# A change to a kernel

A Trainium2 kernel in raw Bass. Each change is traced through the code before it is run; then its result is given, and at the end why.

## The inputs

From the reference program:

~~~python
kernel_name = 'mk_adaln_attn_ffn_d1_seqx_r4_091a1c'
~~~

The reference program's inputs, by name, type and shape:

~~~text
x: float32 [32, 64, 1024]
itok_B_8_3872: int32 [32]
itok_B_0_15: int32 [32]
L0_cond_log_dt: float32 [64]
L0_cond_C: float32 [64, 64, 2]
L0_cond_log_A_real: float32 [64, 64]
L0_cond_A_imag: float32 [64, 64]
L0_cond_D: float32 [64]
L0_attn_Wq: float32 [1024, 1024]
L0_attn_Wk: float32 [256, 1024]
L0_attn_Wv: float32 [256, 1024]
L0_attn_Wo: float32 [1024, 1024]
L0_cond2_weights: float32 [16, 64, 64]
L0_ffn_W_base: float32 [1024, 1024]
L0_ffn_gate_W: float32 [8, 1024]
L0_ffn_A: float32 [8, 8, 1024]
L0_ffn_B: float32 [8, 1024, 8]
~~~

## The kernel

This version passes the check below. Parts that the changes do not touch are left out, as marked.

~~~python
from contextlib import ExitStack
import concourse.bass as bass
import numpy as np
from concourse import mybir
F32 = mybir.dt.float32
F32R = mybir.dt.float32r
I32 = mybir.dt.int32
U32 = mybir.dt.uint32
ALU = mybir.AluOpType
ACT = mybir.ActivationFunctionType
AX_X = mybir.AxisListType.X
P = 128
NB, S, L = 32, 64, 1024
TOK = NB * S
NJ = L // P
NMODE = 64
HD, NKV, REP = 32, 8, 4
NG = NKV // 4
NQT = NG * REP
NPAIR = NB // 2
NE, RANK = 8, 8
NPROJ = NE + NE * RANK
NBASE = NPROJ + L
JOINT = [(0, 256), (256, 676), (676, NBASE)]
NCOND = 16
SCALING = 2.0
HB = 32
HGRP = 8
NHG = S // HGRP
HALF = P // 2
GP = HGRP // 2
KROW = P - 1 + L
ROUND = 12582912.0
SIN_SCALE = 6.283184
TWO_PI = 2.0 * np.pi
def _short(v, bits):
    m, e = np.frexp(v)
    return float(np.ldexp(np.round(m * 2.0 ** bits), int(e) - bits))
PI_A = 6.28125
PI_B = _short(TWO_PI - PI_A, 11)
PI_C = float(TWO_PI - PI_A - PI_B)
CONSTS = {}
def _layout(*fields):
    at = 0
    for name, n in fields:
        CONSTS[name] = (at, n)
        at += n
    return at
NCONST = _layout(("ident", P), ("cos", S), ("sin", S), ("causal", S), ("pos", NJ), ("step", HB),
                 ("off", 3), ("off_rad", 3), ("half_pi", 1), ("chan", 1), ("iota8", NE))
def constants():
    t = np.zeros((P, NCONST), np.float32)
    def put(name, v):
        at, n = CONSTS[name]
        t[:, at:at + n] = v
# ... lines 56 to 74 left out
    return t
def across(ap, n):
    return ap.unsqueeze(1).to_broadcast([ap.shape[0], n, ap.shape[1]])
def along(ap, n):
    return ap.unsqueeze(2).to_broadcast([ap.shape[0], ap.shape[1], n])
def build(nc, x_conv, x_nat, lens, cond, modes, d_skip,
          w_qk, w_v, w_o, w_cond, w_ffn, w_b, consts, out):
    ctx = ExitStack()
    with ctx:
        def sb(name, shape, dt=F32, stack=ctx):
            return stack.enter_context(nc.sbuf_tensor(name, shape, dt))
        def signal(name):
            return ctx.enter_context(nc.semaphore(name))
        def signals(name, ring):
            return [signal(f"{name}{i}") for i in range(ring)]
        kpad = nc.dram_tensor("kpad", [S, KROW + 1], F32, kind="Internal")
        k_dram = nc.dram_tensor("k_rows", [NG, P, TOK], F32, kind="Internal").ap()
        q_dram = nc.dram_tensor("q_rows", [NB, P, NQT, S], F32, kind="Internal").ap()
        v_dram = nc.dram_tensor("v_rows", [TOK, NKV * HD], F32, kind="Internal").ap()
        x1_dram = nc.dram_tensor("x1_scratch", [TOK, L], F32, kind="Internal").ap()
        ps = ctx.enter_context(nc.psum_tensor("ps", [P, 8, 512], F32))
        cst = sb("cst", [P, NCONST])
        def C(name):
            at, n = CONSTS[name]
            return cst[:, at:at + n]
        s12 = ExitStack()
        y = [sb(f"y_{n}", [P, NJ, NB, S], F32R, s12) for n in ("hi", "lo")]
        WR = 3
        W_FIRST = 6
        wraw = sb("wraw", [P, WR, NJ * P], F32, s12)
        wsp = [sb(f"w12_{n}", [P, WR, NJ * P], F32R, s12) for n in ("hi", "lo")]
        s1 = ExitStack()
        TR = 3
        toep = sb("toep", [P, TR, L + HALF], F32, s1)
        XH, XR = 2, 2
# ... lines 110 to 118 left out
        GC = HGRP * HB
# ... lines 120 to 122 left out
        ltab, rtab = ph[:, 0, :], ph[:, 1, :]
        ksb = sb("ksb", [P, 2, 2, GP * HB], F32, s1)
        s1.close()
        s2 = ExitStack()
        RR = 2
        rot = sb("rot", [P, RR, 512], F32, s2)
        rc = sb("rc", [P, RR, 512], F32, s2)
        SR = 3
        rf = sb("rf", [P, SR, 512], F32, s2)
        q_0 = sb("q_0", [P, 2, NQT, S], F32, s2)
        kc = sb("kc", [P, 2, NG, P], F32, s2)
        VR = 4
        vc = sb("vc", [P, VR, 2, 2, 4 * HD], F32, s2)
        CR = 3
        sc = sb("sc", [P, CR, 1024], F32, s2)
        stat = sb("stat", [P, CR, 3, 16], F32, s2)
        causal = sb("causal", [P, REP, S], F32, s2)
        cidx_i = sb("cidx_i", [P, NB], I32, s2)
        cidx = sb("cidx", [P, NPAIR], U32, s2)
        s2.close()
        s12.close()
        used = {}
        def fill(stack, name, upto):
            n = upto - sum(used.get(stack, []))
            take(stack, name, [P, n])
        def take(stack, name, shape, dt=F32):
            used.setdefault(stack, []).append(int(np.prod(shape[1:])))
            return sb(name, shape, dt, stack)
        Y_END = 2 * NJ * NB * S
        W_PART = WR * NJ * P
        ROPE_AT = Y_END + 3 * W_PART
        Q_AT = ROPE_AT + (2 * RR + SR) * 512
        QTOK = TOK // 4
        y_cols = [p[:].rearrange("p j b s -> p j (b s)") for p in y]
        def wo(part, t):
            return y_cols[part][:, 2 * (t % 4):2 * (t % 4) + 2, t // 4 * QTOK:(t // 4 + 1) * QTOK]
# ... lines 159 to 162 left out
        def wo_raw(t):
            return raw_cols[:, 2 * (t % 4):2 * (t % 4) + 2, t // 4 * QTOK:(t // 4 + 1) * QTOK]
        def ot(part, i):
            return y_cols[part][:, 2 * (i % 2):2 * (i % 2) + 2, 2 * QTOK:3 * QTOK]
        s3 = ExitStack()
        def spare(name, part, j, shape):
            fill(s3, f"before_{name}", (part * NJ + j) * 4 * QTOK + 2 * QTOK)
            return take(s3, name, shape)
# ... lines 171 to 182 left out
        WB_EARLY = 6
        wb_late = [take(s4, f"wb_{t}", [P, 2, NBASE], F32R) for t in range(WB_EARLY, NJ)]
        fill(s4, "rest_of_y_hi", Y_END // 2)
        NH = NE * RANK
# ... lines 187 to 196 left out
        WB_FREE = 4
# ... lines 198 to 215 left out
        st_stg = signals("st_stg", SR)
        ld_w3, ld_q, ld_k = signals("ld_w3", NQT), signals("ld_q", 2), signals("ld_k", 2)
        ld_v, ld_x = signals("ld_v", VR), signals("ld_x", 3)
# ... lines 219 to 221 left out
        a_set, v_set, v_rho, v_ang, v_cs = [signal(n) for n in (
            "a_set", "v_set", "v_rho", "v_ang", "v_cs")]
        g_zero, v_cidx, v_len, v_valid = [signal(n) for n in (
            "g_zero", "v_cidx", "v_len", "v_valid")]
        g_mag, a_mag, v_ph, v_round, a_sin, v_tab = [signal(n) for n in (
            "g_mag", "a_mag", "v_ph", "v_round", "a_sin", "v_tab")]
        pe_k, v_kl, v_ke, v_k = [signal(n) for n in (
            "pe_k", "v_kl", "v_ke", "v_k")]
        pe_conv, v_mask, a_yhi, g_ylo = [signal(n) for n in (
            "pe_conv", "v_mask", "a_yhi", "g_ylo")]
        a_whi, g_wlo, pe_unit = [signal(n) for n in (
            "a_whi", "g_wlo", "pe_unit")]
        pe_v, a_v = signal("pe_v"), signal("a_v")
        pe_m, v_rot, v_rcos, g_rsin, g_rsum = [signal(n) for n in (
            "pe_m", "v_rot", "v_rcos", "g_rsin", "g_rsum")]
        g_zero3, a_w3, v_w3, g_w3 = [signal(n) for n in (
            "g_zero3", "a_w3", "v_w3", "g_w3")]
        pe_s, v_sc, v_max, g_sub, a_exp, v_sum, v_rec, g_prob = [signal(n) for n in (
            "pe_s", "v_sc", "v_max", "g_sub", "a_exp", "v_sum", "v_rec", "g_prob")]
        v_pt, pe_o, a_othi, v_otlo, pe_y, a_pr, g_x1 = [signal(n) for n in (
            "v_pt", "pe_o", "a_othi", "v_otlo", "pe_y", "a_pr", "g_x1")]
        a_p4, g_p4, a_w4, v_w4 = [signal(n) for n in (
            "a_p4", "g_p4", "a_w4", "v_w4")]
        pe_mix, a_xfhi, v_xflo = [signal(n) for n in (
# ... lines 246 to 249 left out
        v_wts, v_base = signal("v_wts"), signal("v_base")
        def bank(n):
            return ps[:, n, :]
        PASSES = ((0, 0), (0, 1), (1, 0))
        names64 = ("dt", "ar", "rho", "rho32", "th", "k", "r", "vr", "v32", "e1", "tanh", "sh", "ch",
                   "cm1", "nr", "ni", "den", "t0", "t1", "t2", "gr", "gi", "cr", "ci")
        def M(name):
            return t64[:, names64.index(name), :]
        LOGDT, LOGA, AIM, CRE, CIM = (prm[:, i, :] for i in range(5))
        def load_parameters(sp):
            for half in (slice(0, NMODE), slice(NMODE, P)):
                sp.dma_start(prm[half, :, :], modes).then_inc(ld_prm, 16)
            sp.dma_start(cst[:], consts).then_inc(ld_cst, 16)
            load_x_conv(sp, 0)
            sp.wait_ge(g_zero, 2)
            sp.dma_start(kpad.ap()[:, 0:P - 1], zeros).then_inc(st_zero, 16)
            skip = d_skip.rearrange("(a g u k) -> k a g u", a=1, u=2, k=GP)
            for k in range(GP):
                sp.dma_start(d_at[k * HB:k * HB + 1, :, :], skip[k], allow_slow_non_contiguous=True).then_inc(ld_d, 16)
            sp.dma_start(len_i[:], lens.partition_broadcast(P)).then_inc(ld_len, 16)
        def decay_rates(act):
            act.wait_ge(ld_prm, 16 * 2)
            act.activation(M("dt"), LOGDT, ACT.Exp).then_inc(a_set, 1)
            act.activation(M("ar"), LOGA, ACT.Exp).then_inc(a_set, 1)
            act.wait_ge(v_rho, 1)
            act.activation(M("e1"), M("rho"), ACT.Exp).then_inc(a_set, 1)
            act.activation(M("tanh"), M("rho"), ACT.Tanh, scale=0.5).then_inc(a_set, 1)
        def magnitudes(act, g):
            for i in range(2):
                act.wait_ge(g_mag, 2 * g + i + 1)
                act.activation(mg[:, i, :], mg[:, i, :], ACT.Exp).then_inc(a_mag, 1)
        def sines(act, g):
            act.wait_ge(v_round, 3 * (g + 1))
            for i in range(3):
                act.activation(rn[:, i, :], rn[:, i, :], ACT.Sin, scale=-SIN_SCALE,
                                          bias=C("off_rad")[:, i:i + 1]).then_inc(a_sin, 1)
        def first_magnitudes_and_sines(act):
            magnitudes(act, 0)
            act.wait_ge(v_ang, 1)
            act.wait_ge(ld_cst, 16)
            act.activation(M("sh"), M("r"), ACT.Sin, scale=0.5).then_inc(a_set, 1)
            act.activation(M("ch"), M("r"), ACT.Sin, scale=0.4999998, bias=C("half_pi")).then_inc(a_set, 1)
            sines(act, 0)
        def exponents(gp, g):
            if 2 * g > 0:
                gp.wait_ge(v_tab, 2 * g)
            hs = slice(g * HGRP, (g + 1) * HGRP)
            for i, r in enumerate(("rho32", "rho")):
                gp.tensor_tensor(mg[:, i, :].rearrange("p (h s) -> p h s", s=HB), along(M(r)[:, hs], HB),
                                            across(C("step"), HGRP), ALU.mult).then_inc(g_mag, 1)
        def first_exponents(gp):
            gp.memset(zeros, 0.0).then_inc(g_zero, 1)
            gp.memset(d_at[:], 0.0).then_inc(g_zero, 1)
            gp.wait_ge(ld_cst, 16)
            gp.wait_ge(v_rho, 1)
            exponents(gp, 0)
        def chain(v, ins):
            ins.then_inc(v_set, 1)
            chain.n += 1
            if chain.n > 0:
                v.wait_ge(v_set, chain.n)
        chain.n = 0
        def phase_rates(v):
            v.wait_ge(a_set, 2)
            chain(v, v.tensor_scalar(M("ar"), M("ar"), -1.0, None, ALU.mult))
            chain(v, v.tensor_tensor(M("rho"), M("ar"), M("dt"), ALU.mult))
            v.tensor_scalar(M("rho32"), M("rho"), float(HB), None, ALU.mult).then_inc(v_rho, 1)
            chain(v, v.tensor_tensor(M("th"), AIM, M("dt"), ALU.mult))
            chain(v, v.tensor_scalar(M("k"), M("th"), 1.0 / TWO_PI, ROUND, ALU.mult, ALU.add))
# ... lines 319 to 324 left out
            chain(v, v.tensor_scalar(M("t1"), M("t0"), ROUND, None, ALU.subtract))
            v.scalar_tensor_tensor(M("v32"), M("vr"), float(HB), M("t1"), ALU.mult, ALU.subtract).then_inc(v_ang, 1)
            v.wait_ge(v_ang, 1)
        def phases(v, g):
            hs = slice(g * HGRP, (g + 1) * HGRP)
            for i, r in enumerate(("v32", "vr")):
                v.tensor_tensor(ph[:, i, :].rearrange("p (h s) -> p h s", s=HB), along(M(r)[:, hs], HB),
                                          across(C("step"), HGRP), ALU.mult).then_inc(v_ph, 1)
            v.wait_ge(v_ph, 5 * g + 2)
            for i, part in enumerate((0, 0, 1)):
                v.tensor_scalar(rn[:, i, :], ph[:, part, :], C("off")[:, i:i + 1], ROUND, ALU.add, ALU.add).then_inc(v_ph, 1)
            v.wait_ge(v_ph, 5 * g + 5)
            for i, part in enumerate((0, 0, 1)):
                v.scalar_tensor_tensor(rn[:, i, :], rn[:, i, :], ROUND, ph[:, part, :],
                                                    ALU.subtract, ALU.subtract).then_inc(v_round, 1)
# ... lines 340 to 367 left out
        def tables(v, g):
            hs = slice(g * HGRP, (g + 1) * HGRP)
            v.wait_ge(a_sin, 3 * (g + 1))
            for i, c in enumerate(("cr", "ci")):
                w = rn[:, i, :].rearrange("p (h s) -> p h s", s=HB)
                chain(v, v.tensor_tensor(w, w, along(M(c)[:, hs], HB), ALU.mult))
            chain(v, v.tensor_tensor(rn[:, 0, :], rn[:, 0, :], rn[:, 1, :], ALU.subtract))
            v.wait_ge(a_mag, 2 * (g + 1))
            if g > 0:
                v.wait_ge(pe_k, g)
            v.tensor_tensor(ltab, rn[:, 0, :], mg[:, 0, :], ALU.mult).then_inc(v_tab, 1)
            v.tensor_tensor(rtab, rn[:, 2, :], mg[:, 1, :], ALU.mult).then_inc(v_tab, 1)
        def kernels_pe(pe, g):
            pe.wait_ge(v_tab, 2 * (g + 1))
            if g > 0:
                pe.wait_ge(v_ke, g)
            for u in range(2):
                cols = slice(u * P, (u + 1) * P)
                for r in range(2):
                    rows = slice(r * HALF, (r + 1) * HALF)
                    mm = pe.matmul(ps[:, 6 + r, cols], ltab[rows, cols], rtab[rows, cols], start=True, stop=True)
            mm.then_inc(pe_k, 1)
        def kernels_out(v, g):
            v.wait_ge(pe_k, g + 1)
# ... lines 392 to 398 left out
            v.wait_ge(v_kl, g + 1)
            v.tensor_tensor(k, k, high, ALU.add).then_inc(v_ke, 1)
            v.wait_ge(v_ke, g + 1)
            k0 = k.rearrange("p u (i b) -> p u i b", b=HB)[:, :, :, 0]
            v.tensor_tensor(k0, k0, along(d_at[:, g, :], GP), ALU.add).then_inc(v_k, 1)
        def store_kernels(sp, g):
            sp.wait_ge(v_k, g + 1)
            heads = kpad.ap()[g * HGRP:(g + 1) * HGRP, P - 1:P - 1 + L].rearrange("(u k) (a b) -> k a u b", u=2, b=HB)
            for k in range(GP):
                sp.dma_start(heads[k], ksb[k * HB:(k + 1) * HB, g % 2, :, k * HB:(k + 1) * HB]).then_inc(st_k[g % 2 * GP + k], 16)
        def head(n, r):
            return n // GP * HGRP + r * GP + n % GP
        def load_x_conv(sp, t):
            if t >= XR:
                sp.wait_ge(pe_conv, (t - XR + 1) * XH)
            halves = x_conv.rearrange("(c q) h n -> q c h n", c=2)
            for r in range(2):
                first = head(t * XH, r)
                sp.dma_start(xc[r * HALF:(r + 1) * HALF, t % XR, :, :, :], halves[:, :, first:first + XH, :]).then_inc(ld_xc[t % XR], 16)
        def load_toeplitz(sp, n):
            if n - TR + 1 > 0:
                sp.wait_ge(pe_conv, n - TR + 1)
            for r in range(2):
                sp.dma_start(toep[r * HALF:(r + 1) * HALF, n % TR, :],
                             bass.AP(kpad, head(n, r) * (KROW + 1) + 0, [[1, HALF], [1, L + HALF]])).then_inc(ld_toep[n % TR], 16)
# ... lines 424 to 442 left out
        def wide(pe, n, c, d, start, stop=False, first=None, end=NJ):
            at = d * P + (1 - c) * HALF
            first = d if first is None else first
            for r in range(2):
                rows = slice(r * HALF, (r + 1) * HALF)
                mm = pe.matmul(ps[:, 2 * (n % 3) + r, first * NB:end * NB], toep[rows, n % TR, at:at + P],
                               xc[rows, n // XH % XR, 1 - c, n % XH, (first - d) * NB:(end - d) * NB],
                               start=start, stop=stop)
            return mm
        def narrow(pe, n, c, d, start, stop=False):
            for half in range(2):
                at = d * P + (1 + half - c) * HALF
                for r in range(2):
                    rows = slice(r * HALF, (r + 1) * HALF)
                    mm = pe.matmul(ps[half * HALF:(half + 1) * HALF, 2 * (n % 3) + r, d * NB:NJ * NB], toep[rows, n % TR, at:at + HALF],
                                   xc[rows, n // XH % XR, 1 - c, n % XH, 0:(NJ - d) * NB],
                                   start=start, stop=stop)
            return mm
        def convolve(pe, n):
            t = n // XH
            pe.wait_ge(ld_xc[t % XR], 16 * 2 * (t // XR + 1))
            if n - 2 > 0:
                pe.wait_ge(v_mask, n - 2)
            pe.wait_ge(ld_toep[n % TR], 16 * 2 * (n // TR + 1))
            if n % 2 == 0:
# ... lines 468 to 473 left out
            else:
# ... lines 475 to 480 left out
                for d in range(1, NJ // 2):
                    for c in range(2):
                        mm = wide(pe, n, c, d, start=False, stop=(d == NJ // 2 - 1 and c == 1))
            mm.then_inc(pe_conv, 1)
        def conv_matmuls(pe):
            kernels_pe(pe, 0)
            for n in range(S // 2):
                convolve(pe, n)
                if n == 0:
                    kernels_pe(pe, 1)
                if n % GP == 3 and n // GP + 2 < NHG:
                    kernels_pe(pe, n // GP + 2)
        def conv_masks(v):
# ... lines 494 to 503 left out
            for n in range(S // 2):
# ... lines 505 to 508 left out
                if n - 1 > 0:
                    v.wait_ge(a_yhi, n - 1)
                if n - 1 > 0:
                    v.wait_ge(g_ylo, n - 1)
                pair = ps[:, 2 * (n % 3):2 * (n % 3) + 2, 0:NJ * NB]
                v.tensor_tensor(ym[:, n % 2, :, :], pair,
                                across(valid[:].rearrange("p j b -> p (j b)"), 2), ALU.mult).then_inc(v_mask, 1)
                if n == 0:
                    kernels_out(v, 1)
# ... lines 518 to 521 left out
        def y_pair(part, n, i):
            return y[part][:, :, :, head(n, i)]
        def ym_pair(n, i):
            return ym[:, n % 2, i, :].rearrange("p (j b) -> p j b", b=NB)
        def conv_hi(act):
            magnitudes(act, 1)
            sines(act, 1)
            for n in range(S // 2):
# ... lines 530 to 535 left out
                if n == W_FIRST + 13:
                    weight_hi(act, 0)
                act.wait_ge(v_mask, n + 1)
                act.activation(y_pair(0, n, 0), ym_pair(n, 0), ACT.Copy)
                act.activation(y_pair(0, n, 1), ym_pair(n, 1), ACT.Copy).then_inc(a_yhi, 1)
        def conv_lo(gp):
            exponents(gp, 1)
            for n in range(S // 2):
                g = n // GP
                if n % GP == 0 and g + 2 < NHG:
                    exponents(gp, g + 2)
                gp.wait_ge(a_yhi, n + 1)
                gp.tensor_tensor(y_pair(1, n, 0), ym_pair(n, 0), y_pair(0, n, 0).bitcast(F32), ALU.subtract)
                gp.tensor_tensor(y_pair(1, n, 1), ym_pair(n, 1), y_pair(0, n, 1).bitcast(F32), ALU.subtract).then_inc(g_ylo, 1)
                if n == W_FIRST + 9:
                    value_weight_lo(gp, 0)
                if n == W_FIRST + 13:
                    value_weight_lo(gp, 1).then_inc(g_wlo, 1)
                if n == W_FIRST + 17:
                    weight_lo(gp, 0)
        NU = NG + NQT
        def w_slot(m):
            return slice(0, 2) if m < 0 else slice((m + 2) % WR, (m + 2) % WR + 1)
        def w_loaded(eng, m):
            s = w_slot(m).start
            eng.wait_ge(ld_w[s], 16 * (2 if m < 0 else (m - 1) // WR + 3 if s == 0 else m // WR + 1))
        def w_users(m):
            return 0 if m <= 0 else 1 if m < WR else m - WR + 2
        def load_weights(sp, m):
            if w_users(m) > 0:
                sp.wait_ge(a_whi, w_users(m))
            if w_users(m) > 0:
                sp.wait_ge(g_wlo, w_users(m))
            s = w_slot(m).start
            sp.dma_start(wraw[:, s, :], w_qk[m]).then_inc(ld_w[s], 16)
        def weight_hi(act, m):
            w_loaded(act, m)
            if w_users(m) > 0:
                act.wait_ge(pe_unit, w_users(m))
            act.activation(wsp[0][:, w_slot(m), :], wraw[:, w_slot(m), :], ACT.Copy).then_inc(a_whi, 1)
        def value_weight_lo(gp, part):
            gp.wait_ge(a_whi, 1)
            return gp.tensor_tensor(wsp[1][:, part, :], wraw[:, part, :], wsp[0][:, part, :].bitcast(F32), ALU.subtract)
        def weight_lo(gp, m):
            gp.wait_ge(a_whi, m + 2)
            gp.tensor_tensor(wsp[1][:, w_slot(m), :], wraw[:, w_slot(m), :],
                                        wsp[0][:, w_slot(m), :].bitcast(F32), ALU.subtract).then_inc(g_wlo, 1)
        NVB = TOK // P // 2
        Z = NU - 1
        TAIL = 4 * (NU - 3)
        ORDER = [(m, g) for m in range(NU - 3) for g in range(4)] + [(m, g) for g in range(4) for m in range(NU - 3, NU)]
        N_Z = [ORDER.index((Z, g)) for g in range(4)]
        LEAD = N_Z[1]
        def next_weights(n):
            return {TAIL - 2: NU - 2, TAIL: NU - 1}.get(n, n // 4 + 1 if n % 4 == 0 and n < TAIL else None)
        def kq_bank(n):
            m, g = ORDER[n]
            return bank(4 * (m % 2) + g) if n < TAIL else bank(4 + (n - TAIL) % 4)
        def tile_done(eng, n):
            m, g = ORDER[n]
            if g < 3:
                eng.wait_ge(pe_m, sum(other < 3 for _, other in ORDER[:n + 1]))
            else:
                eng.wait_ge(pe_unit, m + 2)
        def stores_up_to(n):
            return 16 * sum(2 if k < NVB else 1 for k in range(n % SR, n + 1, SR))
        def stored(eng, n):
            eng.wait_ge(st_stg[n % SR], stores_up_to(n))
        def qkv_transfers(sp):
            load_weights(sp, 1)
            load_weights(sp, 2)
            for n in range(NVB):
                sp.wait_ge(a_v, n + 1)
                for t in range(2):
                    tok = slice((2 * n + t) * P, (2 * n + t + 1) * P)
                    sp.dma_start(v_dram[tok, :], rf[:, n % SR, t * 256:(t + 1) * 256]).then_inc(st_stg[n % SR], 16)
            for i, (m, g) in enumerate(ORDER):
                n = NVB + i
                if i % 4 == 0 and i // 4 + WR < NU:
                    load_weights(sp, i // 4 + WR)
                if (m, g) == (NG + 1, 0):
                    for last in range(NVB + 4 * NG, NVB + 4 * NG + SR):
                        stored(sp, last)
                    load_kv(sp, 0)
                    load_kv(sp, 1)
                if i == LEAD + 1:
                    tile_done(sp, LEAD)
                    for t in range(4, NQT):
                        load_w3(sp, t)
                if i == LEAD + 3:
                    load_kv(sp, 2)
                    load_q(sp, 2)
                if i == 4 * NU - 1:
                    sp.wait_ge(pe_unit, NU + 1)
                    sp.dma_start(cidx_i[:], cond.partition_broadcast(P)).then_inc(ld_cond, 16)
                    load_residual(sp, 0)
                    load_residual(sp, 1)
                    load_kv(sp, 3)
                    load_q(sp, 3)
                sp.wait_ge(g_rsum, i + 1)
                src = rf[:, n % SR, :]
                if m < NG:
                    sp.dma_start(k_dram[m, :, g * 512:(g + 1) * 512], src).then_inc(st_stg[n % SR], 16)
                else:
                    sp.dma_start(q_dram[8 * g:8 * g + 8, :, m - NG, :].rearrange("b p s -> p b s"), src.rearrange("p (b s) -> p b s", s=S)).then_inc(st_stg[n % SR], 16)
                if (m, g) == (Z, 0):
                    for last in range(n - SR + 1, n + 1):
                        stored(sp, last)
                    load_q(sp, 0)
                    for t in range(4):
                        load_w3(sp, t)
                    load_q(sp, 1)
            for n in range(NVB + 4 * NU - SR, NVB + 4 * NU):
                stored(sp, n)
        def qkv_matmuls(pe):
            yt = [p.rearrange("p j b s -> p j (b s)") for p in (y[0][:], y[1][:])]
            wv = [w[:, 0:2, :].rearrange("p a n -> p (a n)").rearrange("p (j d) -> p j d", j=NJ) for w in wsp]
            pe.wait_ge(v_mask, S // 2)
            pe.wait_ge(v_ke, NHG)
            pe.wait_ge(a_yhi, S // 2)
            pe.wait_ge(g_ylo, S // 2)
            pe.wait_ge(a_whi, 1)
            pe.wait_ge(g_wlo, 1)
            for n in range(NVB):
                for t in range(2):
                    tok = slice((2 * n + t) * P, (2 * n + t + 1) * P)
                    for j in range(NJ):
                        for a, b in PASSES:
                            mm = pe.matmul(ps[:, n, t * 256:(t + 1) * 256], yt[a][:, j, tok], wv[b][:, j, :],
                                           start=(j == 0 and a + b == 0), stop=(j == NJ - 1 and a == 1))
                mm.then_inc(pe_v, 1) if n < NVB - 1 else mm.then_inc(pe_unit, 1)
            for n, (m, g) in enumerate(ORDER):
                if g == 0:
                    pe.wait_ge(a_whi, m + 2)
                    pe.wait_ge(g_wlo, m + 2)
                lead = n - LEAD
                if 0 <= lead < CR:
                    scores(pe, lead)
                if lead in (4, 6):
                    values(pe, (lead - 4) // 2)
                if lead == 5:
                    scores(pe, CR)
                w = [x[:, w_slot(m).start, :].rearrange("p (j d) -> p j d", j=NJ) for x in wsp]
                if m < 2:
                    pe.wait_ge(a_v, 4 * m + g + 1)
                elif n < TAIL:
                    pe.wait_ge(v_rcos, n - 7)
                else:
                    pe.wait_ge(v_rcos, max(n - 3, TAIL - 7 + (n - TAIL)) if n >= TAIL + 4 else n - 7)
                for j in range(NJ):
                    for a, b in PASSES:
                        mm = pe.matmul(kq_bank(n), w[a][:, j, :], yt[b][:, j, g * 512:(g + 1) * 512],
                                       start=(j == 0 and a + b == 0), stop=(j == NJ - 1 and a == 1))
                mm.then_inc(pe_m, 1) if g < 3 else mm.then_inc(pe_unit, 1)
        def v_ready(eng, n):
            if n < NVB - 1:
                eng.wait_ge(pe_v, n + 1)
            else:
                eng.wait_ge(pe_unit, 1)
        def staging_free(eng, n):
            if n >= SR:
                stored(eng, n - SR)
        def qkv_hi(act):
            act.wait_ge(g_ylo, S // 2)
            for n in range(NVB):
                v_ready(act, n)
                staging_free(act, n)
                act.activation(rf[:, n % SR, :], bank(n), ACT.Copy).then_inc(a_v, 1)
            for n in range(4 * NU):
                if next_weights(n) is not None:
                    weight_hi(act, next_weights(n))
            for t in range(4):
                wo_hi(act, t)
            exponentials(act, 0)
            exponentials(act, 1)
            exponentials(act, 2)
            for t in range(4, NQT):
                wo_hi(act, t)
        def qkv_rope(v):
            swap = [(i + HD // 2) % HD for i in range(HD)]
            v.wait_ge(g_ylo, S // 2)
            v.tensor_copy(causal[:], across(C("causal"), REP)).then_inc(v_causal, 1)
            for n in range(4 * NU):
                m, g = ORDER[n]
                lead = n - LEAD
                if lead == 0:
                    v.wait_ge(v_causal, 1)
                if 0 <= lead < CR:
                    scale_and_max(v, lead)
                if lead in (1, 2):
                    sums(v, lead - 1)
                if lead == 3:
# ... lines 728 to 743 left out
        def qkv_rope_sin(gp):
            for n in range(4 * NU):
# ... lines 746 to 763 left out
                staging_free(gp, NVB + n)
                gp.tensor_tensor(rf[:, (NVB + n) % SR, :], rot[:, n % RR, :], rc[:, n % RR, :], ALU.add).then_inc(g_rsum, 1)
        NUNIT = 2 * NPAIR
        FIRST = 2
        STEPS = range(FIRST, NUNIT + 2)
        INV_SQRT = 1.0 / float(np.sqrt(HD))
        W4_TILES = {22: (0,), 24: (1,), 26: (2,), 28: (3,), NUNIT: (4,), NUNIT + 1: (5,)}
        WO_GP = (3, 5, 7)
        WO_LO_V = {2: (0,), 3: (1, 2), 5: (4,), 6: (6,)}
        WO_LO_G = {3: (3,), 4: (5,), 6: (7,)}
        def wo_split(eng, t):
            eng.wait_ge(a_w3, t + 1)
            if sum(n not in WO_GP for n in range(t + 1)) > 0:
                eng.wait_ge(v_w3, sum(n not in WO_GP for n in range(t + 1)))
            if sum(n in WO_GP for n in range(t + 1)) > 0:
                eng.wait_ge(g_w3, sum(n in WO_GP for n in range(t + 1)))
        def wo_hi(act, t):
            act.wait_ge(ld_w3[t], 16)
            act.activation(wo(0, t), wo_raw(t), ACT.Copy).then_inc(a_w3, 1)
        def wo_lo(eng, t):
            eng.wait_ge(a_w3, t + 1)
            ins = eng.tensor_tensor(wo(1, t), wo_raw(t), wo(0, t).bitcast(F32), ALU.subtract)
            ins.then_inc(g_w3 if t in WO_GP else v_w3, 1)
        def load_kv(sp, i):
            if i >= 2:
                sp.wait_ge(pe_s, 2 * (i - 2) + 2)
            if i >= VR:
                sp.wait_ge(pe_o, 2 * (i - VR) + 2)
            sp.dma_start(kc[:, i % 2, :, :], k_dram[:, :, i * P:(i + 1) * P].rearrange("t p k -> p t k")).then_inc(ld_k[i % 2], 16)
            rows = v_dram[i * P:(i + 1) * P, :].rearrange("(b j k) c -> k (b j) c", b=2, j=2)
            for quad in range(4):
                G = quad // 2
                sp.dma_start(vc[quad * HB:(quad + 1) * HB, i % VR, :, :, :].rearrange("p b j c -> p (b j) c"),
                             rows[:, :, G * 4 * HD:(G + 1) * 4 * HD]).then_inc(ld_v[i % VR], 16)
        def load_q(sp, i):
            if i >= 2:
                sp.wait_ge(pe_s, 2 * (i - 2) + 2)
            sp.dma_start(q_sb[i % 2][:], q_dram[2 * i:2 * i + 2].rearrange("b p t s -> p b t s")).then_inc(ld_q[i % 2], 16)
        def load_w3(sp, t):
            sp.dma_start(wo_raw(t), w_o[:, t, :].rearrange("p (n c) -> p n c", n=2)).then_inc(ld_w3[t], 16)
        def store_x1(sp, i):
            sp.wait_ge(g_x1, 2 * i + 2)
            sp.dma_start(x1_dram[i * P:(i + 1) * P, :], xr[i % 3][:]).then_inc(st_x1[i % 3], 16)
        def load_residual(sp, i):
            if i >= 3:
                sp.wait_ge(st_x1[(i - 3) % 3], 16 * ((i - 3) // 3 + 1))
            sp.dma_start(xr[i % 3][:], x_nat[i * P:(i + 1) * P, :]).then_inc(ld_x[i % 3], 16)
# ... lines 811 to 828 left out
        def scores(pe, u):
            i, b = u // 2, u % 2
            pe.wait_ge(ld_q[i % 2], 16 * (i // 2 + 1))
            pe.wait_ge(ld_k[i % 2], 16 * (i // 2 + 1))
            if u == 0:
                pe.wait_ge(v_rcos, TAIL)
            else:
                pe.wait_ge(v_sc, u)
            if u >= CR:
                pe.wait_ge(a_othi, u - CR + 1)
                pe.wait_ge(v_otlo, u - CR + 1)
            for rep in range(REP):
                for G in range(NG):
                    for g in range(4):
                        rows = slice(g * HD, (g + 1) * HD)
                        mm = pe.matmul(ps[G * S:(G + 1) * S, g, rep * S:(rep + 1) * S], q_sb[i % 2][rows, b, G * REP + rep, :],
                                       kc[rows, i % 2, G, b * S:(b + 1) * S], start=True, stop=True)
            mm.then_inc(pe_s, 1)
        def values(pe, u):
            i, b = u // 2, u % 2
            pe.wait_ge(ld_v[i % VR], 16 * 4 * (i // VR + 1))
            pe.wait_ge(v_pt, u + 1)
            pe.wait_ge(v_sc, min(u + CR, NUNIT))
            if u > 0:
                pe.wait_ge(a_othi, u)
                pe.wait_ge(v_otlo, u)
            probs = pt[:].rearrange("p (g r j q) -> p g r j q", g=4, r=REP, j=2)
            for j in range(2):
                for quad in range(4):
                    G, late = quad // 2, quad % 2
                    if j > late:
                        continue
                    rows = slice(quad * HB, (quad + 1) * HB)
                    for g in range(4):
                        mm = pe.matmul(ps[g * HD:(g + 1) * HD, quad, 256:384], vc[rows, i % VR, b, j, g * HD:(g + 1) * HD],
                                       probs[rows, g, :, j, :], start=(j == 0), stop=(j == late))
            mm.then_inc(pe_o, 1)
        def o_banks(G):
            return ps[:, 2 * G:2 * G + 2, 256:384].rearrange("p h (r q) -> p h r q", q=HB)
        def o_heads(part, u, G):
            b = u % 2
            return ot(part, u // 2)[:, G, :].rearrange("p (r h q) -> p h r q", r=REP, h=4)[:, 2 * b:2 * b + 2, :, :]
        def o_hi(act, u):
            act.wait_ge(pe_o, u + 1)
            if u >= 4:
                act.wait_ge(pe_y, 2 * (u // 2 - 1))
            act.activation(o_heads(0, u, 0), o_banks(0), ACT.Copy)
            act.activation(o_heads(0, u, 1), o_banks(1), ACT.Copy).then_inc(a_othi, 1)
        def o_lo(v, u):
            v.wait_ge(a_othi, u + 1)
            v.tensor_tensor(o_heads(1, u, 0), o_banks(0), o_heads(0, u, 0).bitcast(F32), ALU.subtract)
            v.tensor_tensor(o_heads(1, u, 1), o_banks(1), o_heads(0, u, 1).bitcast(F32), ALU.subtract).then_inc(v_otlo, 1)
        STOPS = (0, 8, 18, 24)
        def project(pe, i, n, piece):
# ... lines 883 to 897 left out
            if piece == 2:
                mm.then_inc(pe_y, 1)
        def attention_matmuls(pe):
            scores(pe, CR + 1)
# ... lines 902 to 912 left out
        def sc_groups(u):
            return sc[:, u % CR, :].rearrange("p (g k) -> p g k", k=S)
        def scale_and_max(v, u):
            v.wait_ge(pe_s, u + 1)
            v.scalar_tensor_tensor(sc[:, u % CR, :].rearrange("p (g k) -> p g k", g=4), ps[:, 0:4, 0:256], INV_SQRT,
                                   across(causal[:].rearrange("p r k -> p (r k)"), 4), ALU.mult, ALU.add).then_inc(v_sc, 1)
            v.wait_ge(v_sc, u + 1)
            v.tensor_reduce(stat[:, u % CR, 0, :], sc_groups(u), AX_X, ALU.max).then_inc(v_max, 1)
        def subtract_max(gp, u):
            gp.wait_ge(v_max, u + 1)
            gp.tensor_tensor(sc_groups(u), sc_groups(u), along(stat[:, u % CR, 0, :], S), ALU.subtract).then_inc(g_sub, 1)
        def exponentials(act, u):
            act.wait_ge(g_sub, u + 1)
            act.activation(sc[:, u % CR, :], sc[:, u % CR, :], ACT.Exp).then_inc(a_exp, 1)
        def sums(v, u):
            v.wait_ge(a_exp, u + 1)
            v.tensor_reduce(stat[:, u % CR, 1, :], sc_groups(u), AX_X, ALU.add).then_inc(v_sum, 1)
            v.wait_ge(v_sum, u + 1)
            v.reciprocal(stat[:, u % CR, 2, :], stat[:, u % CR, 1, :]).then_inc(v_rec, 1)
        def normalise(gp, u):
            gp.wait_ge(v_rec, u + 1)
            gp.tensor_tensor(sc_groups(u), sc_groups(u), along(stat[:, u % CR, 2, :], S), ALU.mult).then_inc(g_prob, 1)
        def turn_probs(v, u):
            v.wait_ge(g_prob, u + 1)
            if u > 0:
                v.wait_ge(pe_o, u)
            v.transpose(pt[:], sc[:, u % CR, :]).then_inc(v_pt, 1)
# ... lines 940 to 959 left out
        def add_residual(gp, i, n):
            gp.wait_ge(a_pr, 2 * i + n + 1)
            gp.wait_ge(ld_x[i % 3], 16 * (i // 3 + 1))
            x = xr[i % 3][:, n * 512:(n + 1) * 512]
            gp.tensor_tensor(x, pr[:, n, :], x, ALU.add).then_inc(g_x1, 1)
# ... lines 965 to 982 left out
        def take_projection(act, i, n):
            act.wait_ge(pe_y, 2 * i + n + 1)
            if i > 0:
                act.wait_ge(g_x1, 2 * (i - 1) + n + 1)
            act.activation(pr[:, n, :], bank(6 + n), ACT.Copy).then_inc(a_pr, 1)
        def attention_hi(act):
            o_hi(act, 0)
            o_hi(act, 1)
            exponentials(act, CR)
            for w in STEPS:
# ... lines 993 to 1000 left out
                if w == 8 + NPAIR:
                    act.wait_ge(ld_cmix, 16 * NPAIR)
                    act.wait_ge(g_zero3, 2)
                    for b in range(2):
                        r = slice(b * S, (b + 1) * S)
                        for half in range(2):
                            act.activation(mix[half][r, :, b * S:(b + 1) * S], craw[r, half * 8:half * 8 + 8, :],
                                           ACT.Copy).then_inc(a_mix, 1)
                if w == NUNIT:
                    xf_hi(act, 0)
            take_projection(act, NPAIR - 1, 1)
        def load_x1(sp, i):
            if i >= 4:
                sp.wait_ge(st_out[(i - 4) % 4], 16 * ((i - 4) // 4 + 1))
            if i >= NPAIR - 3:
                sp.wait_ge(st_x1[i % 3], 16 * (i // 3 + 1))
            sp.dma_start(x1[i % 4][:], x1_dram[i * P:(i + 1) * P, :]).then_inc(ld_x1[i % 4], 16)
        def load_w4(sp, t):
            sp.dma_start(wb_raw[t][:, 1, :], w_ffn[:, t, :]).then_inc(ld_w4[t], 16)
# ... lines 1020 to 1040 left out
        def mix_channels(pe, i):
# ... lines 1042 to 1047 left out
            for half in range(2):
# ... lines 1049 to 1055 left out
                for t in range(4):
                    at = (half * 4 + t) * P
                    mm = pe.matmul(ps[:, half, t * P:(t + 1) * P], x1[i % 4][:, at:at + P], mix[i // 8][:, i % 8, :],
                                   start=True, stop=True)
                mm.then_inc(pe_mix, 1)
        def joint_bank(i, piece):
            return ps[:, 2 + 3 * (i % 2) + piece, :]
        def own_experts(i):
            lo, hi = JOINT[0]
            return joint_bank(i, 0)[:, hi:hi + hi - NPROJ]
        def joint(pe, i, half):
# ... lines 1067 to 1078 left out
            for t, pieces in order:
# ... lines 1080 to 1086 left out
                if t == NJ - 1 and pieces[0] == 0:
                    mm.then_inc(pe_f, 1)
        turned_h = ps[0:2 * NH, 1, 0:P]
        def turn_h(pe, i):
            pe.wait_ge(v_h, i + 1)
            pe.wait_ge(v_xflo, min(2 * (i + 2), 2 * NPAIR))
            if i > 0:
                pe.wait_ge(v_htlo, i)
            pe.transpose(turned_h, hw[:].rearrange("p a n -> p (a n)"), C("ident")).then_inc(pe_ht, 1)
        def experts(pe, i):
            pe.wait_ge(a_hthi, i + 1)
            pe.wait_ge(v_htlo, i + 1)
            for piece, (lo, hi) in enumerate(JOINT):
                col = slice(max(lo - NPROJ, 0), hi - NPROJ)
                dst = joint_bank(i, piece)[:, 0:hi - lo] if piece else own_experts(i)
                pe.matmul(dst, ht[:], bexp_hi[:, col], start=(piece == 0), stop=False)
                mm = pe.matmul(dst, ht[:], bexp_lo[:, col], start=False, stop=True)
                mm.then_inc(pe_out, 1)
        def ffn_matmuls(pe):
            for i in range(NPAIR + 1):
# ... lines 1107 to 1118 left out
        def xf_hi(act, i):
            if i - 1 > 0:
                act.wait_ge(pe_f, i - 1)
            for half in range(2):
                act.wait_ge(pe_mix, 2 * i + half + 1)
                act.activation(xf[i % 2][:, 0, half * 4:half * 4 + 4, :],
                                           bank(half).rearrange("p (t q) -> p t q", q=P), ACT.Copy).then_inc(a_xfhi, 1)
        def w4_hi(act, t):
            act.wait_ge(ld_w4[t], 16)
            act.activation(wb[t][:, 0, :], wb_raw[t][:, 1, :], ACT.Copy).then_inc(a_w4, 1)
        def w4_lo(v, t):
            v.wait_ge(a_w4, t + 1)
            v.tensor_tensor(wb[t][:, 1, :], wb_raw[t][:, 1, :], wb[t][:, 0, :].bitcast(F32),
                            ALU.subtract).then_inc(v_w4, 1)
        def ffn_hi(act):
# ... lines 1134 to 1136 left out
            act.wait_ge(ld_p4, 16 * 2)
            act.activation(bexp_hi[:], bexp_raw[:], ACT.Copy).then_inc(a_p4, 1)
            for i in range(NPAIR + 1):
                if i >= 1:
# ... lines 1141 to 1145 left out
                    if 3 * (i - 1) > 0:
                        act.wait_ge(pe_out, 3 * (i - 1))
                    act.activation(ht[:], turned_h, ACT.Copy).then_inc(a_hthi, 1)
                if i + 1 < NPAIR:
                    xf_hi(act, i + 1)
        def ffn_expert_lo(gp):
            gp.wait_ge(a_p4, 1)
            gp.tensor_tensor(bexp_lo[:], bexp_raw[:], bexp_hi[:].bitcast(F32), ALU.subtract).then_inc(g_p4, 1)
        GATE_STEPS = 11
        def gate(v, i):
            n0 = GATE_STEPS * i
            def link(k, ins):
                ins.then_inc(v_gate, 1)
                v.wait_ge(v_gate, n0 + k)
# ... lines 1160 to 1188 left out
        def xf_lo(v, i):
            for half in range(2):
                v.wait_ge(a_xfhi, 2 * i + half + 1)
                dst, hi = (xf[i % 2][:, part, half * 4:half * 4 + 4, :] for part in (1, 0))
                v.tensor_tensor(dst, bank(half).rearrange("p (t q) -> p t q", q=P), hi.bitcast(F32),
                                            ALU.subtract).then_inc(v_xflo, 1)
# ... lines 1195 to 1213 left out
        def _(sp):
            load_parameters(sp)
            conv_loads(sp)
            qkv_transfers(sp)
            attention_transfers(sp)
            ffn_transfers(sp)
        @block.gpsimd
        def _(gp):
            first_exponents(gp)
            conv_lo(gp)
            qkv_rope_sin(gp)
            attention_scale(gp)
            ffn_expert_lo(gp)
        @block.scalar
        def _(act):
            decay_rates(act)
            first_magnitudes_and_sines(act)
            conv_hi(act)
            qkv_hi(act)
            attention_hi(act)
            ffn_hi(act)
        @block.vector
        def _(v):
            phase_rates(v)
            first_tables(v)
            conv_masks(v)
            qkv_rope(v)
            attention_softmax(v)
            ffn_gates(v)
        @block.tensor
        def _(pe):
            conv_matmuls(pe)
            qkv_matmuls(pe)
            attention_matmuls(pe)
            ffn_matmuls(pe)
def _layouts(i):
    def head_rows(w, heads):
        return w.reshape(-1, HD, L)[heads].reshape(-1, L)
    def feature_major(w):
        return w.reshape(-1, NJ, P).transpose(2, 1, 0)
# ... lines 1254 to 1273 left out
def kernel(**inputs):
# ... lines 1275 to 1278 left out
    for n, a in enumerate(_layouts({k: np.asarray(v) for k, v in inputs.items()})):
        a = np.ascontiguousarray(a)
        arrays[f"in_{n}_dram"] = a
        args.append(nc.dram_tensor(f"in_{n}_dram", a.shape, mybir.dt.from_np(a.dtype), kind="ExternalInput").ap())
    out = nc.dram_tensor("out_dram", (TOK, L), F32, kind="ExternalOutput").ap()
# ... lines 1284 to 1287 left out
~~~

## The check

Each version is built for the chip and then run in the instruction-level simulator with its race detector on. The run must end, and the outputs must be finite and agree with the reference within bounds. A version can fail by a data race, a semaphore race, a deadlock, NaN or inf, wrong values, a read of memory that it has not written, or a refusal by the build. The simulator fills memory that was never written with NaN and refuses most reads of bytes that still belong to an earlier tile.

## Change 1, to the kernel above

~~~diff
--- before.py
+++ after.py
@@ -90,7 +90,7 @@
         kpad = nc.dram_tensor("kpad", [S, KROW + 1], F32, kind="Internal")
         k_dram = nc.dram_tensor("k_rows", [NG, P, TOK], F32, kind="Internal").ap()
         q_dram = nc.dram_tensor("q_rows", [NB, P, NQT, S], F32, kind="Internal").ap()
-        v_dram = nc.dram_tensor("v_rows", [TOK, NKV * HD], F32, kind="Internal").ap()
+        v_dram = nc.dram_tensor("v_rows", [NG, P, TOK], F32, kind="Internal").ap()
         x1_dram = nc.dram_tensor("x1_scratch", [TOK, L], F32, kind="Internal").ap()
         ps = ctx.enter_context(nc.psum_tensor("ps", [P, 8, 512], F32))
         cst = sb("cst", [P, NCONST])
@@ -132,7 +132,7 @@
         q_0 = sb("q_0", [P, 2, NQT, S], F32, s2)
         kc = sb("kc", [P, 2, NG, P], F32, s2)
         VR = 4
-        vc = sb("vc", [P, VR, 2, 2, 4 * HD], F32, s2)
+        vc = sb("vc", [P, VR, 4, 4, HD], F32, s2)
         CR = 3
         sc = sb("sc", [P, CR, 1024], F32, s2)
         stat = sb("stat", [P, CR, 3, 16], F32, s2)
@@ -231,7 +231,7 @@
             "pe_conv", "v_mask", "a_yhi", "g_ylo")]
         a_whi, g_wlo, pe_unit = [signal(n) for n in (
             "a_whi", "g_wlo", "pe_unit")]
-        pe_v, a_v = signal("pe_v"), signal("a_v")
+        pe_v, v_v = signal("pe_v"), signal("v_v")
         pe_m, v_rot, v_rcos, g_rsin, g_rsum = [signal(n) for n in (
             "pe_m", "v_rot", "v_rcos", "g_rsin", "g_rsum")]
         g_zero3, a_w3, v_w3, g_w3 = [signal(n) for n in (
@@ -580,7 +580,7 @@
             gp.wait_ge(a_whi, m + 2)
             gp.tensor_tensor(wsp[1][:, w_slot(m), :], wraw[:, w_slot(m), :],
                                         wsp[0][:, w_slot(m), :].bitcast(F32), ALU.subtract).then_inc(g_wlo, 1)
-        NVB = TOK // P // 2
+        NVB = 4 * NG
         Z = NU - 1
         TAIL = 4 * (NU - 3)
         ORDER = [(m, g) for m in range(NU - 3) for g in range(4)] + [(m, g) for g in range(4) for m in range(NU - 3, NU)]
@@ -598,17 +598,16 @@
             else:
                 eng.wait_ge(pe_unit, m + 2)
         def stores_up_to(n):
-            return 16 * sum(2 if k < NVB else 1 for k in range(n % SR, n + 1, SR))
+            return 16 * (n // SR + 1)
         def stored(eng, n):
             eng.wait_ge(st_stg[n % SR], stores_up_to(n))
         def qkv_transfers(sp):
             load_weights(sp, 1)
             load_weights(sp, 2)
             for n in range(NVB):
-                sp.wait_ge(a_v, n + 1)
-                for t in range(2):
-                    tok = slice((2 * n + t) * P, (2 * n + t + 1) * P)
-                    sp.dma_start(v_dram[tok, :], rf[:, n % SR, t * 256:(t + 1) * 256]).then_inc(st_stg[n % SR], 16)
+                sp.wait_ge(v_v, n + 1)
+                g, h = n // NG, n % NG
+                sp.dma_start(v_dram[h, :, g * 512:(g + 1) * 512], rf[:, n % SR, :]).then_inc(st_stg[n % SR], 16)
             for i, (m, g) in enumerate(ORDER):
                 n = NVB + i
                 if i % 4 == 0 and i // 4 + WR < NU:
@@ -650,20 +649,31 @@
         def qkv_matmuls(pe):
             yt = [p.rearrange("p j b s -> p j (b s)") for p in (y[0][:], y[1][:])]
             wv = [w[:, 0:2, :].rearrange("p a n -> p (a n)").rearrange("p (j d) -> p j d", j=NJ) for w in wsp]
+            pe.wait_ge(v_ke, NHG)
+            pe.wait_ge(a_whi, 1)
+            pe.wait_ge(g_wlo, 1)
+            def value_tile(h, b0, b1, s0, s1):
+                out = ps[:, h, :].rearrange("p (b s) -> p b s", s=S)[:, 0:b1 - b0, s0:s1]
+                out = out if b0 == 0 else bank(h + NG * (b0 // 8))
+                for j in range(NJ):
+                    for a, b in PASSES:
+                        mm = pe.matmul(out, wv[a][:, j, h * P:(h + 1) * P], y[b][:, j, b0:b1, s0:s1],
+                                       start=(j == 0 and a + b == 0), stop=(j == NJ - 1 and a == 1))
+                return mm
+            pe.wait_ge(v_mask, S // 2 - 2)
+            pe.wait_ge(a_yhi, S // 4)
+            pe.wait_ge(g_ylo, S // 4)
+            for h in range(NG):
+                value_tile(h, 0, 8, 0, S // 2)
             pe.wait_ge(v_mask, S // 2)
-            pe.wait_ge(v_ke, NHG)
             pe.wait_ge(a_yhi, S // 2)
             pe.wait_ge(g_ylo, S // 2)
-            pe.wait_ge(a_whi, 1)
-            pe.wait_ge(g_wlo, 1)
-            for n in range(NVB):
-                for t in range(2):
-                    tok = slice((2 * n + t) * P, (2 * n + t + 1) * P)
-                    for j in range(NJ):
-                        for a, b in PASSES:
-                            mm = pe.matmul(ps[:, n, t * 256:(t + 1) * 256], yt[a][:, j, tok], wv[b][:, j, :],
-                                           start=(j == 0 and a + b == 0), stop=(j == NJ - 1 and a == 1))
-                mm.then_inc(pe_v, 1) if n < NVB - 1 else mm.then_inc(pe_unit, 1)
+            for h in range(NG):
+                value_tile(h, 0, 8, S // 2, S).then_inc(pe_v, 1)
+            for g in range(1, 4):
+                for h in range(NG):
+                    mm = value_tile(h, 8 * g, 8 * g + 8, 0, S)
+                    mm.then_inc(pe_v, 1) if (g, h) != (3, NG - 1) else mm.then_inc(pe_unit, 1)
             for n, (m, g) in enumerate(ORDER):
                 if g == 0:
                     pe.wait_ge(a_whi, m + 2)
@@ -677,7 +687,7 @@
                     scores(pe, CR)
                 w = [x[:, w_slot(m).start, :].rearrange("p (j d) -> p j d", j=NJ) for x in wsp]
                 if m < 2:
-                    pe.wait_ge(a_v, 4 * m + g + 1)
+                    pe.wait_ge(v_v, 4 * m + g + 1)
                 elif n < TAIL:
                     pe.wait_ge(v_rcos, n - 7)
                 else:
@@ -697,10 +707,6 @@
                 stored(eng, n - SR)
         def qkv_hi(act):
             act.wait_ge(g_ylo, S // 2)
-            for n in range(NVB):
-                v_ready(act, n)
-                staging_free(act, n)
-                act.activation(rf[:, n % SR, :], bank(n), ACT.Copy).then_inc(a_v, 1)
             for n in range(4 * NU):
                 if next_weights(n) is not None:
                     weight_hi(act, next_weights(n))
@@ -715,6 +721,10 @@
             swap = [(i + HD // 2) % HD for i in range(HD)]
             v.wait_ge(g_ylo, S // 2)
             v.tensor_copy(causal[:], across(C("causal"), REP)).then_inc(v_causal, 1)
+            for n in range(NVB):
+                v_ready(v, n)
+                staging_free(v, n)
+                v.transpose(rf[:, n % SR, :], bank(n)).then_inc(v_v, 1)
             for n in range(4 * NU):
                 m, g = ORDER[n]
                 lead = n - LEAD
@@ -790,11 +800,11 @@
             if i >= VR:
                 sp.wait_ge(pe_o, 2 * (i - VR) + 2)
             sp.dma_start(kc[:, i % 2, :, :], k_dram[:, :, i * P:(i + 1) * P].rearrange("t p k -> p t k")).then_inc(ld_k[i % 2], 16)
-            rows = v_dram[i * P:(i + 1) * P, :].rearrange("(b j k) c -> k (b j) c", b=2, j=2)
             for quad in range(4):
                 G = quad // 2
-                sp.dma_start(vc[quad * HB:(quad + 1) * HB, i % VR, :, :, :].rearrange("p b j c -> p (b j) c"),
-                             rows[:, :, G * 4 * HD:(G + 1) * 4 * HD]).then_inc(ld_v[i % VR], 16)
+                keys = v_dram[G, :, i * P:(i + 1) * P].rearrange("(g k) c -> k g c", g=4)
+                sp.dma_start(vc[quad * HB:(quad + 1) * HB, i % VR, :, :, :].rearrange("p g a d -> p g (a d)"),
+                             keys).then_inc(ld_v[i % VR], 16)
         def load_q(sp, i):
             if i >= 2:
                 sp.wait_ge(pe_s, 2 * (i - 2) + 2)
@@ -860,7 +870,7 @@
                         continue
                     rows = slice(quad * HB, (quad + 1) * HB)
                     for g in range(4):
-                        mm = pe.matmul(ps[g * HD:(g + 1) * HD, quad, 256:384], vc[rows, i % VR, b, j, g * HD:(g + 1) * HD],
+                        mm = pe.matmul(ps[g * HD:(g + 1) * HD, quad, 256:384], vc[rows, i % VR, g, 2 * b + j, :],
                                        probs[rows, g, :, j, :], start=(j == 0), stop=(j == late))
             mm.then_inc(pe_o, 1)
         def o_banks(G):
~~~

### Trace

1. The diff, hunk by hunk.
- `v_dram` becomes `[NG, P, TOK]`. NG = 8//4 = 2, so this is [2, 128, 2048].
- `vc` becomes `[P, VR, 4, 4, HD]`, 512 floats per slot.
- Semaphore `a_v` becomes `v_v`.
- `NVB = 4 * NG`.
- `stores_up_to` counts one DMA per tile on `st_stg`.
- The V store on SP now moves one [128, 512] tile and waits on `v_v`.
- `qkv_matmuls`: new `value_tile`, new early waits, PSUM banks 0 to 7, `pe_v`, `pe_unit`.
- The k/q matmuls wait on `v_v` for m < 2.
- `qkv_hi` loses the eight copies into `rf`; `qkv_rope` gains eight `v.transpose` into `rf`.
- `load_kv` rewrites the V load; `values` indexes `vc` by `g, 2 * b + j`.

2. Sizes. Old `v_dram` held 2048·256 = 524288 floats, and new holds 2·128·2048 = 524288. The `vc` slot was 2·2·128 = 512, and is now 4·4·32 = 512, so no SBUF address moves. Old NVB was 2048/128/2 = 8 and new NVB is 8. Later constants such as `NVB + i` keep their meaning.

3. Do the value matmuls compute the right thing? The stationary operand is `wv[a][:, j, h*128:(h+1)*128]`, and the moving one is `y[b][:, j, b0:b1, s0:s1]`, 8 batches by 32 or 64 positions, so 256 or 512 columns. Output partitions are 32g+d for group h. PASSES give (0,0), (0,1), (1,0): start only at j=0 on the first, stop at j=7 with a=1. Both operands are F32R. At b0=0 the output is bank h, with columns b·64+s. At b0 = 8, 16, 24 the bank is h + 2·(b0//8), giving 2 to 7. Legal in size and placement.

4. Does the second half of tiles 0 and 1 spoil the first half? Both groups lie in one bank. The second group's start clears bits for the whole 2 KiB bank, but the first group has already ended with its stop, and the Trainium skill's page on PSUM states that only bits are cleared, not data. The second group writes only s 32..63. The first half's values survive.

5. Are the y columns for the first half written? `head(n, r) = n//4*8 + r*4 + n%4`. For n = 0..15 this covers 0..31. `pe.wait_ge(a_yhi, S // 4)` is 16, and ACT increments once after the second copy of each n, so n = 15 gives 16. `g_ylo` likewise. The hi and lo parts of s < 32 are present.

6. Are banks 0 and 1 free at the early tiles? The new line is `pe.wait_ge(v_mask, S // 2 - 2)`, which is 30. `conv_masks` increments `v_mask` once per n, so 30 means masks n = 0..29 have completed. Convolution n writes banks `2 * (n % 3) + r`:
- n = 29: 29%3 = 2, banks 4 and 5.
- n = 30: 30%3 = 0, banks 0 and 1.
- n = 31: 31%3 = 1, banks 2 and 3.
The mask of n = 30 reads `ps[:, 2 * (n % 3):2 * (n % 3) + 2, 0:NJ * NB]`, which is banks 0 and 1, columns 0..255. It raises `v_mask` from 30 to 31, one above the awaited value.

7. The rule the ring itself follows: `convolve` waits `v_mask >= n - 2` before overwriting the banks of n-3. For n = 30 that is 28, so masks up to 27 are done, and 27 used banks 0 and 1. The value tiles take the place of n = 33 and would need 31. The threshold of 30 is one short.

8. Does another wait close it? Taken in turn:
- `convolve(pe, 31)` waits `v_mask >= 29`, less than 30.
- `v_ke >= NHG` = 8: the last kernel group is g = 7, which PE issues after n = 23 (`n // GP + 2`). The vector side in `conv_masks` is partly left out, but its placement cannot follow mask 30 by any printed line; the later convolutions need those kernels, since n = 28 reads heads 56 to 63 of group 7. So `v_ke` = 8 precedes convolution 28.
- `a_whi >= 1` and `g_wlo >= 1`: the latter comes at n = W_FIRST+13 = 19 of `conv_lo`.
- `a_yhi >= 16`, `g_ylo >= 16`: n = 15.
None requires mask 30. The full `pe.wait_ge(v_mask, S // 2)` stands only after the first `for h in range(NG)` loop.

9. Do bytes overlap? `value_tile(0, 0, 8, 0, 32)` writes bank 0 columns b·64+0..31 for b = 0..7. Batches 0..3 fall at 0..31, 64..95, 128..159, 192..223, inside the 0..255 that mask 30 reads. h = 1 does the same in bank 1. So a PE write and a DVE read on the same bytes, same bank and all quadrants, have no ordering. Convolution 31 sits between them on PE in time, but it carries no wait on mask 30.

10. The remaining places: the transpose. `v.transpose(rf[:, n % SR, :], bank(n))` reads one PSUM input in fp32 and writes SBUF. By 32×32 blocks, rf[32g+k, 32·blk+d] = bank[32g+d, 32·blk+k]. `turn_probs` uses the same instruction on [128, 1024], where `values` relies on this block layout. `v_ready(v, n)` waits pe_v n+1 for n < 7 and pe_unit 1 for n = 7. PE gives 2 from the second halves plus 5 more, 7 in all, then pe_unit. Bank n is complete each time.

11. Staging. For n >= 3 `staging_free` awaits `16*((n-3)//3+1)`; tile 3 needs 16 on `st_stg0`, posted by the single store of tile 0. At tile 7 it is slot 1, n-SR = 4, 32. The counts fit. `load_kv(0)` comes after `stored` for tiles 16, 17, 18, which covers every slot's V stores.

12. Layout through DRAM. The store sends tile n = 2g+h to `v_dram[h, :, g*512:...]`. The load takes `v_dram[G, :, i*128:(i+1)*128]` as k, g, c, shape [32, 4, 128], with c = 32·a+d and a = 2b+j. The destination is [32, 4, 128]. The matmul reads `vc[rows, i % VR, g, 2 * b + j, :]`, head (G, g), right keys. Four DMAs of 16 match `16 * 4`.

13. The removed ACT block took `v_ready` and `staging_free` with it. `weight_hi(1)` still waits pe_unit >= w_users(1) = 1 before overwriting slot 0, which is the end of all value matmuls. K tile n < 8 uses bank n and waits `v_v` n+1, so the transpose has read it. These hold.

14. Weighing. Layout, counts and operands hold. The early value tiles wait for 30 masks where the last user of banks 0 and 1 is the 31st. The missing edge exists on every schedule, so a detector that follows synchronisation should report PE's write to bank 0 against the vector read of mask n = 30, before any wrong value would be compared. A data race is forecast.

Verdict before the run: it fails with a data race (chance of passing: 4 in 100).

### Result

The version failed with a data race.

~~~text
PsumBankConflict: PSUM bank conflict (core 0): PE WRITE(ps) and the earlier DVE READ(ps) both use PSUM bank 0, partitions 0-31, and nothing orders them: the earlier instruction is DVE instruction #198 and engine PE is only synchronized with DVE instructions through #197.
Prior Instruction I-2497 : DVE TensorTensor wait:S[g_ylo]>=29 out=[dt.float32@ym_set:[[1024, 128], [1, 512]]] in=[dt.float32@ps_set:[[4096, 128], [512, 2], [1, 256]], dt.float32@valid_set:[[256, 128], [0, 2], [1, 256]]] op=AluOpType.mult  update:S[v_mask]++1
Current Instruction I-5563 :  PE Matmult wait:S[g_ylo]>=16 out=[dt.float32@ps_set:[[4096, 128], [64, 8], [1, 32]]] in=[dt.float32r@y_hi_set:[[16384, 128], [64, 8], [1, 32]], dt.float32r@w12_hi_set:[[3072, 128], [1, 128]]] start_tensor_calc=True stop_tensor_calc=False tile_size=(128, 128) tile_position=(0, 0) 
~~~

## Trying a fix

Steps 6 to 9 found it. I-2497, DVE #198, waits `g_ylo` 29, so it is mask n = 30; PE's I-5563, waiting `g_ylo` 16, opens bank 0 synchronized only through #197. The early tiles must await 31 masks, not 30.

~~~diff
--- before.py
+++ after.py
@@ -661,5 +661,5 @@
                                        start=(j == 0 and a + b == 0), stop=(j == NJ - 1 and a == 1))
                 return mm
-            pe.wait_ge(v_mask, S // 2 - 2)
+            pe.wait_ge(v_mask, S // 2 - 1)
             pe.wait_ge(a_yhi, S // 4)
             pe.wait_ge(g_ylo, S // 4)
~~~

With 31 awaited, mask n = 30 has finished reading banks 0 and 1 before the early tiles; mask 31 reads banks 2 and 3, written only after the wait for 32. Mask 30 waits on nothing from those tiles, so no cycle arises. The remaining risk is a hidden fault in the transposes, the V layout or left-out lines, none of which the failing run reached. Their printed counts and indices agree, so a pass is likely. Chance of passing: 88 in 100.

The patched version passed the check.

The run confirms that awaiting one more mask cures the race, with no later fault in the simulator; the patched version was not run on a chip. It gives up the overlap of mask n = 30 with the early tiles. "Mask 30 waits on nothing from those tiles" leaned partly on left-out lines of `conv_masks`. "none of which the failing run reached" is too wide: it had reached the mask loop, parts of which are left out.

## Why change 1 failed

The deciding rule is on the Trainium skill's PSUM page: engines must be ordered per bank and quadrant, and a TensorE write overlapping a VectorE read there raises `PSUM_COLLISION` and can return wrong data. The matmul could also overwrite unmasked values, so a run on a chip could go wrong. Before the change, PE awaited `v_mask` at `S // 2` ahead of every value matmul.

The trace in hindsight. Steps 6 to 9 decided it. One step slipped: step 8 says "n = 28 reads heads 56 to 63", but `head(28, r)` gives 56 and 60; n = 28..31 together cover 56 to 63. Both heads lie in group 7, so its conclusion stands. That step also leaned on the partly left-out `conv_masks` and on the left-out `conv_loads`; the message confirms the missing order. The patched version, which keeps all else, settles the layout, transpose and staging doubts of steps 10 to 13 for the simulator.

To carry over. When work is moved ahead of a full drain into a rotating set of PSUM banks, find the last index that uses each target bank in the quadrants to be written. Where the consumer's count rises by one per index from 0, wait until it is at least that index plus one, unless another wait already orders the two.
